# A change to a kernel

A Trainium2 kernel in raw Bass. Each change is traced through the code before it is run; then its result is given, and at the end why.

## The inputs

From the reference program:

~~~python
kernel_name = 'mk_macaron_d1_jaxref_r4_401141'
_drawn_inputs = setup_inputs
def setup_inputs(seed: int=0):
    np.random.seed(seed)
    _w = jnp.asarray
    def _L0_attn_setup():
        import jax, jax.numpy as jnp
        import numpy as np
        B, L, D, H = (2, 512, 256, 16)
        d = D // H
        key = jax.random.key(seed)
        ks = jax.random.split(key, 6)
        X = jax.random.normal(ks[0], (B, L, D), dtype=jnp.float32)
        scale = 0.02
        Wq = scale * jax.random.normal(ks[1], (D, D), dtype=jnp.float32)
        Wk = scale * jax.random.normal(ks[2], (D, D), dtype=jnp.float32)
        Wv = scale * jax.random.normal(ks[3], (D, D), dtype=jnp.float32)
        Wc = scale * jax.random.normal(ks[4], (D, D), dtype=jnp.float32)
        Ltri = scale * jax.random.normal(ks[5], (H, d, d), dtype=jnp.float32)
        return {'X': X, 'Wq': Wq, 'Wk': Wk, 'Wv': Wv, 'Wc': Wc, 'Ltri': Ltri}
    _L0_attn_in = _L0_attn_setup()
    def _L0_ffn_setup():
        import math
        import jax, jax.numpy as jnp
        import numpy as np
        TOP_K = 2
        CAP_FACTOR = 1.25
        CLAMP = 10000.0
        key = jax.random.key(seed)
        k1, k2, k3, k4, k5 = jax.random.split(key, 5)
        B, S, D, F, E = (4, 512, 256, 1024, 8)
        std = 0.02
        return {'x': jax.random.normal(k1, (B, S, D), dtype=jnp.float32), 'Wr': jax.random.normal(k2, (D, E), dtype=jnp.float32) * std, 'W1': jax.random.normal(k3, (E, D, F), dtype=jnp.float32) * std, 'W3': jax.random.normal(k4, (E, D, F), dtype=jnp.float32) * std, 'W2': jax.random.normal(k5, (E, F, D), dtype=jnp.float32) * std}
    _L0_ffn_in = _L0_ffn_setup()
    _d = {'L0_attn_X': _L0_attn_in['X'], 'L0_attn_Wq': _L0_attn_in['Wq'], 'L0_attn_Wk': _L0_attn_in['Wk'], 'L0_attn_Wv': _L0_attn_in['Wv'], 'L0_attn_Wc': _L0_attn_in['Wc'], 'L0_attn_Ltri': _L0_attn_in['Ltri'], 'L0_ffn_Wr': _L0_ffn_in['Wr'], 'L0_ffn_W1': _L0_ffn_in['W1'], 'L0_ffn_W3': _L0_ffn_in['W3'], 'L0_ffn_W2': _L0_ffn_in['W2']}
    _x0 = _d['L0_attn_X']
    _d['L0_attn_X'] = jax.random.normal(jax.random.fold_in(jax.random.key(seed), 1), (4, 2048, 256), dtype=_x0.dtype)
    del _x0
    return _d
def setup_inputs(seed=0):
    import zlib
    import numpy as np
    out = dict(_drawn_inputs(seed))
    spreads = {}
    factors = {'L0_attn_Wq': 3.036,
     'L0_attn_Wk': 2.973,
     'L0_attn_Wv': 3.026,
     'L0_attn_Wc': 2.998,
     'L0_attn_Ltri': 4.086,
     'L0_ffn_Wr': 12.063,
     'L0_ffn_W1': 3.937,
     'L0_ffn_W3': 3.898,
     'L0_ffn_W2': 3.884}
    for name, (base, spread) in spreads.items():
        noise = np.random.default_rng([zlib.crc32(name.encode()), seed]).standard_normal(out[name].shape)
        drawn = base * np.exp(spread * noise) if base else spread * noise
        out[name] = jnp.asarray(drawn.astype(out[name].dtype))
    for name, factor in factors.items():
        out[name] = (out[name] * factor).astype(out[name].dtype)
    return out
~~~

## The kernel

This version passes the check below. Parts that the changes do not touch are left out, as marked.

~~~python
from contextlib import ExitStack
import concourse.bass as bass
from concourse import mybir
F32 = mybir.dt.float32
F32R = mybir.dt.float32r
BF16 = mybir.dt.bfloat16
I32 = mybir.dt.int32
U32 = mybir.dt.uint32
ALU = mybir.AluOpType
ACT = mybir.ActivationFunctionType
AX_X = mybir.AxisListType.X
P = 128
T = 4 * 2048
D = 256
KD = D // P
E = 8
TOPK = 2
F = 1024
KF = F // P
CAP = -(-T * TOPK * 5 // (4 * E))
H = 16
HD = D // H
HH = P // HD
NC = 4
GT = NC * P
G = T // GT
GB = 2048 // GT
TS = 256
TPE = CAP // TS
# ... lines 30 to 34 left out
PIECE = WCOLS // PIECES
NR = 8
GR = T // (NR * P)
ROWS = T + TS
# ... lines 39 to 44 left out
def wait(eng, sem, value):
    if isinstance(value, int) and value <= 0:
        return
    eng.wait_ge(sem, value)
def wait_alone(eng, sem, value, passed):
    eng.wait_ge(sem, value)
    eng.sem_inc(passed, 1)
def mm3(pe, out, a, b, first, last):
    pe.matmul(out, a[0], b[0], start=first, stop=False)
    pe.matmul(out, a[0], b[1], start=False, stop=False)
    return pe.matmul(out, a[1], b[0], start=False, stop=last)
class Memory:
    def __init__(self, nc, ctx, prefix):
        self.nc, self.ctx, self.prefix = nc, ctx, prefix
    def sb(self, name, shape, dt=F32):
        return self.ctx.enter_context(self.nc.sbuf_tensor(self.prefix + name, shape, dt))
    def ps(self, name):
        return self.ctx.enter_context(self.nc.psum_tensor(self.prefix + name, [P, 512], F32))
    def sem(self, name):
        return self.ctx.enter_context(self.nc.semaphore(self.prefix + name))
def inverse_root(dve, y, seed, v):
# ... lines 66 to 69 left out
    for _ in range(3):
        s = seed.bitcast(F32)
        dve.tensor_tensor(s, y, y, ALU.mult)
        dve.drain()
        dve.scalar_tensor_tensor(s, s, -0.5, v, ALU.mult, ALU.mult)
        dve.drain()
        dve.scalar_tensor_tensor(y, s, 1.5, y, ALU.add, ALU.mult)
        dve.drain()
class Norm:
    def __init__(self, m, name, n):
        self.n = n
        self.stats = m.sb(name + "_stats", [P, n, 6])
        self.mv = m.sb(name + "_mv", [P, n, 2])
# ... lines 83 to 89 stand in the diff
        for c in range(self.n):
            dve.bn_aggr(self.mv[:, c, :], self.stats[:, c, :])
        dve.drain()
# ... lines 93 to 108 stand in the diff
        self.idx = m.sb("r_idx", [P, n, TOPK])
        self.oh = m.sb("r_oh", [P, n, TOPK, E])
        self.chosen = m.sb("r_chosen", [P, n, E], BF16)
        self.diff = m.sb("r_diff", [P, n])
        self.exp = m.sb("r_exp", [P, n])
        self.den = m.sb("r_den", [P, n])
        self.prob = m.sb("r_prob", [P, n, TOPK])
        self.pos = m.sb("r_pos", [P, n, E])
        self.ohpos = m.sb("r_ohpos", [P, n, TOPK, E])
        self.slotf = m.sb("r_slotf", [P, n, TOPK])
        self.slot = m.sb("r_slot", [P, n, TOPK], I32)
        self.row = m.sb("r_row", [P, n, TOPK], I32)
# ... lines 121 to 123 left out
        self.at = m.sb("r_at", [P, n, TOPK])
        self.entry = [m.sb(f"r_entry{b}", [P, n, TOPK, 2]) for b in range(bufs)]
        self.entry_at = [m.sb(f"r_entry_at{b}", [P, n, TOPK], I32) for b in range(bufs)]
        self.bufs = bufs
        self.more = m.sb("r_more", [P, E])
        self.seen = m.sb("r_seen", [P, E], BF16)
        self.xn_ready = m.sem("r_xn_ready")
        self.turned = m.sem("r_turned")
        self.xnT_ready = m.sem("r_xnT_ready")
        self.lg_made = m.sem("r_lg_made")
        self.diff_ready = m.sem("r_diff_ready")
        self.exp_ready = m.sem("r_exp_ready")
        self.chosen_ready = m.sem("r_chosen_ready")
        self.rank_made = m.sem("r_rank_made")
        self.rank_read = m.sem("r_rank_read")
        self.entry_ready = m.sem("r_entry_ready")
        self.entered = [m.sem(f"r_entered{b}") for b in range(bufs)]
        self.seen_ready = m.sem("r_seen_ready")
        self.count_made = m.sem("r_count_made")
# ... lines 143 to 146 left out
    def transposes(self, pe, g, xn):
        pe.wait_ge(self.xn_ready, g + 1)
        for b in range(self.n // 2):
            if b >= len(self.turn_banks):
                pe.wait_ge(self.xnT_ready, self.n // 2 * g + b + 1 - len(self.turn_banks))
            bank = self.turn_banks[b % len(self.turn_banks)]
            for c in range(2):
                for h in range(KD):
                    at = (h * 2 + c) * P
                    ins = pe.transpose(bank[:, at:at + P], xn[:, 2 * b + c, h * P:(h + 1) * P], self.k.ident[:])
            ins.then_inc(self.turned, 1)
# ... lines 158 to 163 left out
    def logits(self, pe, g):
        pe.wait_ge(self.xnT_ready, self.n // 2 * (g + 1))
        for c in range(self.n):
            at = self.LG_AT + c * E
            for h in range(KD):
                ins = pe.matmul(self.lg_bank[:, at:at + E], self.xnT[:, h, c * P:(c + 1) * P], self.k.wr[:, h, :],
                                start=(h == 0), stop=(h == KD - 1))
        ins.then_inc(self.lg_made, 1)
    def choose(self, dve, g):
        n = self.n
        dve.wait_ge(self.lg_made, g + 1)
        dve.tensor_scalar(self.lg[:], self.lg_bank[:, self.LG_AT:self.LG_AT + n * E].rearrange("p (c e) -> p c e", c=n),
                          -CLAMP, CLAMP, ALU.max, ALU.min)
        dve.drain()
        for c in range(n):
            dve.max(self.top[:, c, :], self.lg[:, c, :])
        dve.drain()
        dve.tensor_tensor(self.diff[:], self.top[:, :, 1], self.top[:, :, 0], ALU.subtract).then_inc(self.diff_ready, 1)
        for c in range(n):
            dve.max_index(self.topi[:, c, :], self.top[:, c, :], self.lg[:, c, :])
        dve.drain()
        dve.tensor_copy(self.idx[:], self.topi[:, :, 0:TOPK])
        dve.drain()
        dve.tensor_tensor(self.oh[:], self.k.expert[:].unsqueeze(1).unsqueeze(1).broadcast_to([P, n, TOPK, E]),
                          self.idx[:].unsqueeze(3).broadcast_to([P, n, TOPK, E]), ALU.is_equal)
        dve.drain()
        dve.tensor_tensor(self.chosen[:], self.oh[:, :, 0, :], self.oh[:, :, 1, :],
                          ALU.add).then_inc(self.chosen_ready, 1)
# ... lines 192 to 196 left out
    def ranks(self, pe, g):
        n, out = self.n, self.rank_out()
        pe.wait_ge(self.chosen_ready, g + 1)
# ... lines 200 to 206 left out
    def place(self, dve, g, b, entered):
        n, entry, entry_at = self.n, self.entry[b], self.entry_at[b]
        dve.wait_ge(self.rank_made, g + 1)
        dve.tensor_tensor(self.pos[:], self.rank_out(),
                          self.k.region[:].unsqueeze(1).broadcast_to([P, n, E]), ALU.add).then_inc(self.rank_read, 1)
        dve.tensor_reduce(self.more[:], self.chosen[:].rearrange("p c e -> p e c"), AX_X, ALU.add)
        dve.drain()
        dve.tensor_tensor(self.seen[:], self.seen[:], self.more[:], ALU.add).then_inc(self.seen_ready, 1)
# ... lines 215 to 230 left out
        wait(dve, self.entered[b], entered)
        token = self.k.token[:].rearrange("p (g c) -> p g c", c=n)
        token = token[:, g] if isinstance(g, int) else token[:, bass.ds(g, 1)].rearrange("p o c -> p (o c)")
        dve.tensor_copy(entry[:, :, :, 0].bitcast(I32), token.unsqueeze(2).broadcast_to([P, n, TOPK]))
        dve.tensor_scalar(entry[:, :, :, 1], self.prob[:], 0.5, None, ALU.mult)
        dve.drain()
        dve.tensor_tensor(entry_at[:], self.at[:], self.drop[:], ALU.add).then_inc(self.entry_ready, 1)
    def enter(self, pool, g, b):
        wait_alone(pool, self.entry_ready, g + 1, self.k.passed)
        for c in range(self.n):
            for j in range(TOPK):
                pool.indirect_dma_start(
                    self.table, bass.IndirectOffsetOnAxis(ap=self.entry_at[b][:, c, j:j + 1], axis=0),
                    self.entry[b][:, c, j, :], None,
                    bounds_check=SLOTS - 1, oob_is_err=False).then_inc(self.entered[b], 16)
# ... lines 246 to 256 stand in the diff
        dve.drain()
        dve.tensor_scalar(cnti, cnti, TS.bit_length() - 1, None, ALU.logical_shift_right)
        dve.drain()
        dve.tensor_scalar(cnt, cnti, 1.0, None, ALU.max)
        dve.drain()
        dve.tensor_copy(ntile[:], cnt)
        dve.tensor_tensor_scan(scan, cnt, zero, 0.0, ALU.add, ALU.add)
        dve.memset(first_tile[:, 0:1], 0.0)
        dve.drain()
        dve.tensor_copy(first_tile[:, 1:E + 1], scan)
class Setup:
    def __init__(self, m, k, inputs, bank_b, bank_m):
        self.k, self.inputs, self.pb, self.pm = k, inputs, bank_b, bank_m
        self.raw_qk = m.sb("su_raw_qk", [P, KD, 2 * D])
        self.raw_vk = m.sb("su_raw_vk", [P, KD, 2 * D])
        self.wc = m.sb("su_wc", [P, KD, D])
        self.lt = m.sb("su_lt", [P, KD, HD])
        self.low = m.sb("su_low", [P, P])
        self.lbd = m.sb("su_lbd", [P, KD, P])
        self.bbd = m.sb("su_bbd", [P, KD, P])
        self.wr_loaded, self.loads = m.sem("su_wr_loaded"), m.sem("su_loads")
        self.masks0, self.masks = m.sem("su_masks0"), m.sem("su_masks")
        self.split, self.tri_ready = m.sem("su_split"), m.sem("su_tri_ready")
        self.bbd_made, self.bbd_ready = m.sem("su_bbd_made"), m.sem("su_bbd_ready")
        self.fold_made = m.sem("su_fold_made")
    def load_router(self, q):
        q.dma_start(self.k.wr[:], self.inputs["wr"].rearrange("(k p) n -> p k n", p=P)).then_inc(self.wr_loaded, 16)
    def load(self, q):
        inputs, loads = self.inputs, self.loads
        def by_k(w):
            return w.rearrange("(k p) n -> p k n", p=P)
        q.dma_start(self.raw_qk[:, :, 0:D], by_k(inputs["wqT"])).then_inc(loads, 16)
        q.dma_start(self.raw_qk[:, :, D:2 * D], by_k(inputs["wkT"])).then_inc(loads, 16)
        q.dma_start(self.raw_vk[:, :, 0:D], by_k(inputs["wvT"])).then_inc(loads, 16)
        q.dma_start(self.raw_vk[:, :, D:2 * D], by_k(inputs["wkT"])).then_inc(loads, 16)
        q.dma_start(self.wc[:], by_k(inputs["wcT"])).then_inc(loads, 16)
        q.dma_start(self.lt[:], inputs["ltriT"].rearrange("(a h) k e -> (h k) a e", a=KD)).then_inc(loads, 16)
    def make_masks(self, pool):
# ... lines 295 to 304 left out
        pool.memset(k.ones[:], 1.0).then_inc(masks0, 1)
# ... lines 306 to 355 left out
    def fold_heads(self, pe):
        pe.wait_ge(self.tri_ready, KD)
        for a in range(KD):
            ins = pe.matmul(self.pb[:, a * P:(a + 1) * P], self.lbd[:, a, :], self.lbd[:, a, :], start=True, stop=True)
        ins.then_inc(self.bbd_made, 1)
        pe.wait_ge(self.bbd_ready, 1)
        for a in range(KD):
            ins = pe.matmul(self.pm[:, a * D:(a + 1) * D], self.bbd[:, a, :], self.wc[:, a, :], start=True, stop=True)
# ... lines 364 to 366 left out
def load_expert(sp, w, e, raw, raw_loaded, n):
    w1, w3, w2 = w
    pick = (lambda t: t[e]) if isinstance(e, int) else (lambda t: t[bass.ds(e, 1)].rearrange("o a b -> (o a) b"))
    for q in range(PIECES):
        wait(sp, raw_loaded[q % 2], 16 * (PIECES // 2 * n + q // 2))
        if q * PIECE < W2AT:
            kk, col = divmod(q * PIECE, 2 * F)
            src = pick(w1 if col < F else w3)[kk * P:(kk + 1) * P, col % F:col % F + PIECE]
# ... lines 375 to 391 left out
        xn = [m.sb(f"xn{s}", [P, NR, D]) for s in range(2)]
        zeros = m.sb("zeros", [P, D])
        unfilled = m.sb("unfilled", [P, SCOLS, 2])
        turn_banks = [m.ps(f"turn{i}") for i in range(4)]
# ... lines 396 to 398 left out
        x_loaded = [m.sem(f"x_loaded{s}") for s in range(2)]
# ... lines 400 to 405 left out
        x_g, x1_g, xn_g = (t[0:T, :].rearrange("(g c p) d -> g p c d", p=P, c=NR) for t in (x_in, x1_out, xn_out))
        def group(t, g):
            return t[g] if isinstance(g, int) else t[bass.ds(g, 1)].rearrange("o p c d -> p (o c) d")
# ... lines 409 to 417 left out
                def load(g, s):
                    sp.dma_start(xin[s][:], group(x_g, g)).then_inc(x_loaded[s], 16)
# ... lines 420 to 445 left out
                def step(g, s, i):
                    act.wait_ge(x_loaded[s], 16 * i + 16)
                    act.dma_start(group(x1_g, g), xin[s][:]).then_inc(x_copied[s], 16)
                    r.keep_xnT(act, g)
                    act.dma_start(group(xn_g, g), xn[s][:]).then_inc(xn_stored[s], 16)
                    r.weigh(act, g)
                    if isinstance(g, int) and g == 0:
                        su.high_parts(act)
# ... lines 454 to 466 left out
                def step(g, s, i, last=False):
                    r.choose(dve, g)
                    r.place(dve, g, s, 16 * NR * TOPK * i)
                    if not last:
                        ln(g + 2, s, i + 1)
                    if isinstance(g, int) and g == 0:
                        su.low_parts(dve)
# ... lines 474 to 502 left out
                def step(g, s, i):
                    r.transposes(pe, g, xn[s])
                    wait(pe, r.chosen_ready, g)
                    r.logits(pe, g)
                    wait(pe, r.rank_read, g)
                    r.ranks(pe, g)
# ... lines 509 to 517 left out
def expert_phase(nc, k, name, xn, acc, table, w, slot_a, raw, raw_loaded, tiles, loaded):
    ntile, first_tile = tiles
    with ExitStack() as ctx:
# ... lines 521 to 538 left out
        psy = m.ctx.enter_context(nc.psum_tensor(name + "psy", [P, 2, 512], F32))
# ... lines 540 to 543 left out
        x_loaded = m.sem("x_loaded")
# ... lines 545 to 570 left out
        with nc.Block() as block:
# ... lines 572 to 637 left out
            def _(pe):
                pe.nop().then_inc(x_turned, 1)
                pe.nop().then_inc(y_made, 1)
                def turn(n_loaded):
                    pe.wait_ge(x_loaded, n_loaded)
                    for half in range(KD):
                        for sub in range(2):
                            at = half * TS + sub * P
                            ins = pe.transpose(psx[:, at:at + P], xrow[:, sub, half * P:(half + 1) * P], k.ident[:])
                    ins.then_inc(x_turned, 1)
                def tile(e, s, t, g):
                    hi, lo = slots[s]
                    def wt(at):
                        return hi[:, at:at + P], lo[:, at:at + P]
                    def w2t(f):
                        at = W2AT + f * D
# ... lines 654 to 657 left out
                    for j in range(FJ):
                        pe.wait_ge(hid_ready, 4 * g + j + 1)
                        for fi in range(2):
                            f = 2 * j + fi
                            for ps, base in ((ps1[j % 2], 0), (ps3[j % 2], F)):
                                for kk in range(KD):
                                    ins = mm3(pe, ps[:, fi * TS:(fi + 1) * TS], wt(kk * 2 * F + base + f * P),
# ... lines 665 to 668 left out
                    for j in range(FJ):
                        pe.wait_ge(h_ready, 4 * g + j + 1)
                        for fi in range(2):
                            f = 2 * j + fi
                            for sub in range(2):
                                at = f * TS + sub * P
                                ins = mm3(pe, psy[:, sub, 0:D], (h[0][:, at:at + P], h[1][:, at:at + P]), w2t(f),
# ... lines 676 to 682 left out
            def _(act):
# ... lines 684 to 686 left out
                def high_x(n):
                    act.wait_ge(x_turned, n)
                    act.activation(xT[0][:], psx[:].rearrange("p (k t) -> p k t", k=KD), ACT.Copy).then_inc(x_high, 1)
                def tile(e, s, t, g):
                    if first_of(t):
                        act.wait_ge(y_made, g + 1)
                    for j in range(FJ):
# ... lines 694 to 697 left out
                        act.activation(h[0][:, j * 512:(j + 1) * 512], hid[:, j % 2, :], ACT.Copy).then_inc(h_high, 1)
# ... lines 699 to 707 left out
                    for sub in range(2):
                        ins = act.activation(yrow[:, sub, :], psy[:, sub, 0:D], ACT.Copy, scale=y_weight[:, sub:sub + 1])
                    ins.then_inc(y_kept, 1)
# ... lines 711 to 716 left out
            def _(dve):
                dve.nop().then_inc(hid_ready, 2)
                dve.nop().then_inc(w_low, PIECES)
                def low_w(e, s, q):
                    dve.wait_ge(w_high, PIECES * e + q + 1)
                    dve.tensor_tensor(piece(slots[1 - s][1], q), piece(raw, q), piece(slots[1 - s][0], q).bitcast(F32),
                                      ALU.subtract).then_inc(w_low, 1)
                def low_x(n):
                    dve.wait_ge(x_high, n)
                    dve.tensor_tensor(xT[1][:], psx[:].rearrange("p (k t) -> p k t", k=KD), xT[0][:].bitcast(F32),
                                      ALU.subtract).then_inc(x_ready, 1)
                def tile(e, s, t, g):
                    for j in range(FJ):
                        dve.wait_ge(gated, 4 * g + j + 1)
                        dve.tensor_tensor(hid[:, j % 2, :], ps3[j % 2][:], gate[:, j % 2, :],
                                          ALU.mult).then_inc(hid_ready, 1)
                        dve.wait_ge(h_high, 4 * g + j + 1)
                        at = slice(j * 512, (j + 1) * 512)
                        dve.tensor_tensor(h[1][:, at], hid[:, j % 2, :], h[0][:, at].bitcast(F32),
                                          ALU.subtract).then_inc(h_ready, 1)
                        if first_of(t):
                            for q in with_pair[j]:
                                low_w(e, s, q)
                    low_x(g + 2)
                    if first_of(t):
                        for q in range(before_y[0], PIECES):
                            low_w(e, s, q)
                low_x(1)
                experts(dve, tile)
def middle_phase(nc, k, x1_in, xn_out, x2_out, table, tiles_out):
    ntile, first_tile = tiles_out
# ... lines 748 to 778 stand in the diff
        sc_made = m.sem("sc_made")
        prob_ready = m.sem("prob_ready")
        kv_made = m.sem("kv_made")
        state_ready = m.sem("state_ready")
        fresh = m.sem("fresh")
        y_made = m.sem("y_made")
        y_high = m.sem("y_high")
        y_ready = m.sem("y_ready")
        o_made = m.sem("o_made")
        x2_ready = m.sem("x2_ready")
        x2_stored = m.sem("x2_stored")
        xn2_stored = m.sem("xn2_stored")
        vzero = m.sem("vzero")
# ... lines 792 to 801 stand in the diff
            step(1, False, False)
            with eng.Fori(2, G - 1) as g:
                step(g, False, False)
            step(G - 1, False, True)
        with nc.Block() as block:
# ... lines 807 to 827 stand in the diff
                sp.wait_ge(x2_stored, 16 * G)
                sp.wait_ge(xn2_stored, 16 * G)
# ... lines 830 to 850 stand in the diff
            def _(pe):
                def turn(g):
                    pe.wait_ge(xn_ready, g + 1)
                    for b in range(2):
                        for c in range(2):
                            for h in range(KD):
                                at = (h * 2 + c) * P
                                ins = pe.transpose(wide[b][:, at:at + P], xn[:, 2 * b + c, h * P:(h + 1) * P], k.ident[:])
                        ins.then_inc(turned, 1)
                def project_qk(g):
# ... lines 861 to 867 stand in the diff
                                      (xT[0][:, kk, :], xT[1][:, kk, :]), kk == 0, kk == KD - 1)
                        ins.then_inc(qk_made, 1)
                def project_vk(g, c):
                    wait(pe, vk_kept, 2 * (NC * g + c))
                    rows = slice(c * P, (c + 1) * P)
                    for kk in range(KD):
                        ins = mm3(pe, vk[:], (xT[0][:, kk, rows], xT[1][:, kk, rows]),
                                  (k.wvk[0][:, kk, :], k.wvk[1][:, kk, :]), kk == 0, kk == KD - 1)
                    ins.then_inc(vk_made, 1)
# ... lines 877 to 890 stand in the diff
                def update_state(g, c):
                    pe.wait_ge(vk_kept, 2 * (NC * g + c + 1))
                    wait(pe, state_ready, NC * g + c)
                    for half in range(KD):
                        ins = pe.matmul(kv[:, half * P:(half + 1) * P], kt[c % 2][:, half * P:(half + 1) * P],
                                        vdiag(c, half), start=True, stop=True)
                    ins.then_inc(kv_made, 1)
                def attend(g, c):
                    wait(pe, state_ready, NC * g + c)
                    if c == 0:
                        pe.wait_ge(fresh, g + 1)
                    wait(pe, y_ready, NC * g + c)
                    for half in range(KD):
                        out = yt[:, half * P:(half + 1) * P]
                        pe.matmul(out, state[c % 2][:, half, :], qT[:, half, c * P:(c + 1) * P], start=True, stop=False)
                        for hh in range(HH):
                            h = half * HH + hh
                            if hh % 4 == 0:
                                pe.wait_ge(prob_ready, 16 * g + 4 * c + h // 4 + 1)
                            ins = pe.matmul(out, vpad[c % 2][:, h * P:(h + 1) * P], prob[c % 2][:, h, :],
                                            start=False, stop=(hh == HH - 1))
                        ins.then_inc(y_made, 1)
                def project_out(g, c):
                    pe.wait_ge(y_ready, NC * g + c + 1)
                    wait(pe, x2_ready, NC * g + c)
                    for half in range(KD):
                        ins = mm3(pe, op[:, 0:D], (yT[0][:, half, :], yT[1][:, half, :]),
# ... lines 918 to 945 stand in the diff
            @block.scalar
            def _(act):
                def keep_vk(g, c):
                    act.wait_ge(vk_made, NC * g + c + 1)
                    wait(act, y_made, KD * (NC * g + c - 1))
                    dst = vpad[c % 2]
                    for half in range(KD):
                        at = half * HH * P
                        ins = act.activation(
                            dst[:, at:at + HH * VSTEP].rearrange("p (h x) -> p h x", x=VSTEP)[:, :, 0:HD],
# ... lines 956 to 971 stand in the diff
                        act.activation(yT[0][:], yt[:, 0:KD * P].rearrange("p (a t) -> p a t", a=KD),
                                       ACT.Copy).then_inc(y_high, 1)
                        if c < NC - 1:
# ... lines 975 to 984 stand in the diff
            def _(dve):
                def mask(g, c):
                    wait(dve, y_made, KD * (NC * g + c - 1))
                    for q in range(4):
                        dve.wait_ge(sc_made, 16 * g + 4 * c + q + 1)
                        dve.tensor_tensor(prob[c % 2][:, 4 * q:4 * q + 4, :],
                                          sc[q % 2][:].rearrange("p (h t) -> p h t", h=4),
                                          k.causal[:].unsqueeze(1).broadcast_to([P, 4, P]), ALU.mult).then_inc(prob_ready, 1)
                def advance(g, c):
                    dve.wait_ge(kv_made, NC * g + c + 1)
                    dve.tensor_tensor(update[:], kv[:, 0:KD * P].rearrange("p (a t) -> p a t", a=KD),
                                      k.same_head[:].unsqueeze(1).broadcast_to([P, KD, P]), ALU.mult)
                    dve.drain()
                    wait(dve, y_made, KD * (NC * g + c))
                    dve.tensor_tensor(state[(c + 1) % 2][:], state[c % 2][:], update[:], ALU.add).then_inc(state_ready, 1)
                def low_y(g, c):
                    dve.wait_ge(y_high, NC * g + c + 1)
                    dve.tensor_tensor(yT[1][:], yt[:, 0:KD * P].rearrange("p (a t) -> p a t", a=KD),
# ... lines 1003 to 1048 stand in the diff
class Constants:
    def __init__(self, m, wr_dram):
        self.wr_dram = wr_dram
        self.ident = m.sb("ident", [P, P])
        self.before = m.sb("before", [P, P], BF16)
        self.ones = m.sb("ones", [P, P], BF16)
        self.causal = m.sb("causal", [P, P])
        self.heads = m.sb("heads", [P, HH])
        self.same_head = m.sb("same_head", [P, P])
        self.expert_i = m.sb("expert_i", [P, E], I32)
        self.region_i = m.sb("region_i", [P, E], I32)
        self.later_i = m.sb("later_i", [P, G // GB, GB], I32)
        self.token = m.sb("token", [P, T // P], I32)
        self.spare = m.sb("spare", [P, TS // P], I32)
        self.expert = m.sb("expert", [P, E])
        self.region = m.sb("region", [P, E])
        self.later = m.sb("later", [P, G])
        self.passed = m.sem("passed")
        self.wr = m.sb("wr", [P, KD, E])
        self.wqk = [m.sb(f"wqk{i}", [P, KD, 2 * D], F32R) for i in range(2)]
        self.wvk = [m.sb(f"wvk{i}", [P, KD, 2 * D], F32R) for i in range(2)]
        self.fold = [m.sb(f"fold{i}", [P, KD, D], F32R) for i in range(2)]
def macaron(nc, x, wqT, wkT, wvT, wcT, ltriT, wr, w1, w3, w2, out):
    xn = nc.dram_tensor("normed_rows", (ROWS, D), F32).ap()
    x1 = nc.dram_tensor("x1", (ROWS, D), F32).ap()
    tables = [nc.dram_tensor(f"table{i}", (SLOTS, 2), F32).ap() for i in range(2)]
    weights = (w1, w3, w2)
    with ExitStack() as ctx:
# ... lines 1077 to 1082 left out
        with ExitStack() as early:
            raw = early.enter_context(nc.sbuf_tensor("raw1", [P, WCOLS], F32))
# ... lines 1085 to 1087 left out
        with ExitStack() as late:
            raw = late.enter_context(nc.sbuf_tensor("raw2", [P, WCOLS], F32))
# ... lines 1090 to 1112 left out
~~~

## The check

Each version is built for the chip and then run in the instruction-level simulator with its race detector on. The run must end, and the outputs must be finite and agree with the reference within bounds. A version can fail by a data race, a semaphore race, a deadlock, NaN or inf, wrong values, a read of memory that it has not written, or a refusal by the build. The simulator fills memory that was never written with NaN and refuses most reads of bytes that still belong to an earlier tile.

## Change 1, to the kernel above

~~~diff
--- before.py
+++ after.py
@@ -83,7 +83,8 @@
         self.var = m.sb(name + "_var", [P, n])
         self.rstd = m.sb(name + "_rstd", [P, n])
         self.seed = m.sb(name + "_seed", [P, n], I32)
-    def run(self, dve, src, dst, done):
+        self.shift = m.sb(name + "_shift", [P, n])
+    def deviation(self, dve, src):
         for c in range(self.n):
             dve.bn_stats(self.stats[:, c, :], src(c))
         dve.drain()
@@ -93,16 +94,26 @@
         dve.tensor_scalar(self.var[:], self.mv[:, :, 1], EPS, None, ALU.add)
         dve.drain()
         inverse_root(dve, self.rstd[:], self.seed[:], self.var[:])
+    def measure(self, dve, src, done):
+        self.deviation(dve, src)
+        dve.scalar_tensor_tensor(self.shift[:], self.mv[:, :, 0], -1.0, self.rstd[:], ALU.mult, ALU.mult).then_inc(done, 1)
+    def apply(self, act, src, dst, done):
+        for c in range(self.n):
+            ins = act.activation(dst[:, c, :], src(c), ACT.Identity, scale=self.rstd[:, c:c + 1],
+                                 bias=self.shift[:, c:c + 1])
+        ins.then_inc(done, 1)
+    def run(self, dve, src, dst, done):
+        self.deviation(dve, src)
         for c in range(self.n):
             ins = dve.tensor_scalar(dst[:, c, :], src(c), self.mv[:, c, 0:1], self.rstd[:, c:c + 1],
                                     ALU.subtract, ALU.mult)
         ins.then_inc(done, 1)
 class Router:
-    LG_AT, RANK_AT = 0, 128
-    def __init__(self, m, k, n, turn_banks, lg_bank, rank_bank, table, bufs):
+    def __init__(self, m, k, n, turn_banks, lg_bank, rank_bank, table, bufs, xnT=None, at=0):
         self.k, self.n, self.table = k, n, table
         self.turn_banks, self.lg_bank, self.rank_bank = turn_banks, lg_bank, rank_bank
-        self.xnT = m.sb("r_xnT", [P, KD, n * P])
+        self.LG_AT, self.RANK_AT = at, at + n * E
+        self.xnT = m.sb("r_xnT", [P, KD, n * P]) if xnT is None else xnT
         self.lg = m.sb("r_lg", [P, n, E])
         self.top = m.sb("r_top", [P, n, 8])
         self.topi = m.sb("r_topi", [P, n, 8], U32)
@@ -246,11 +257,11 @@
     def count(self, pe, groups):
         pe.wait_ge(self.seen_ready, groups + 1)
         pe.wait_ge(self.rank_read, groups)
-        pe.matmul(self.rank_bank[:, 0:E], self.k.ones[:], self.seen[:], start=True, stop=True).then_inc(self.count_made, 1)
+        pe.matmul(self.rank_bank[:, self.RANK_AT:self.RANK_AT + E], self.k.ones[:], self.seen[:], start=True, stop=True).then_inc(self.count_made, 1)
     def tiles(self, dve, ntile, first_tile):
         cnt, cnti, scan, zero = self.lg[:, 0, :], self.topi[:, 0, :].bitcast(I32), self.lg[:, 1, :], self.lg[:, 2, :]
         dve.wait_ge(self.count_made, 1)
-        dve.tensor_scalar(cnt, self.rank_bank[:, 0:E], float(CAP), float(TS - 1), ALU.min, ALU.add)
+        dve.tensor_scalar(cnt, self.rank_bank[:, self.RANK_AT:self.RANK_AT + E], float(CAP), float(TS - 1), ALU.min, ALU.add)
         dve.memset(zero, 0.0)
         dve.drain()
         dve.tensor_copy(cnti, cnt)
@@ -748,31 +759,34 @@
     with ExitStack() as ctx:
         m = Memory(nc, ctx, "mi_")
         x1 = m.sb("x1", [P, 2, NC, D])
-        xn = m.sb("xn", [P, NC, D])
+        shared = m.sb("xn", [P, NC * D])
+        xn = shared[:].rearrange("p (c d) -> p c d", c=NC)
         xT = [m.sb("xT_hi", [P, KD, GT], F32R), m.sb("xT_lo", [P, KD, GT], F32R)]
         qT = m.sb("qT", [P, KD, GT])
-        kT = m.sb("kT", [P, KD, GT])
-        qx = [m.sb(f"qx{b}", [P, KD, HH, P]) for b in range(2)]
+        qkT = [m.sb("qkT_hi", [P, 2 * KD, GT], F32R), m.sb("qkT_lo", [P, 2 * KD, GT], F32R)]
+        qx = [[m.sb(f"qx{b}_{part}", [P, KD, HH, P], F32R) for part in ("hi", "lo")] for b in range(2)]
         vpad = [m.sb(f"vpad{b}", [P, KD * HH * P + P]) for b in range(2)]
         kt = [m.sb(f"kt{b}", [P, D]) for b in range(2)]
         prob = [m.sb(f"prob{b}", [P, H, P]) for b in range(2)]
         state = [m.sb(f"state{b}", [P, KD, P]) for b in range(2)]
         update = m.sb("update", [P, KD, P])
         yT = [m.sb("yT_hi", [P, KD, P], F32R), m.sb("yT_lo", [P, KD, P], F32R)]
-        x2 = m.sb("x2", [P, NC, D])
         xn2 = m.sb("xn2", [P, NC, D])
         sc = [m.ps("sc0"), m.ps("sc1")]
         wide = [m.ps("wide0"), m.ps("wide1")]
         vk, yt, kv, op = m.ps("vk"), m.ps("yt"), m.ps("kv"), m.ps("op")
         norm1, norm2 = Norm(m, "n1", NC), Norm(m, "n2", NC)
-        r = Router(m, k, NC, wide, wide[1], wide[1], table, 1)
+        r = Router(m, k, NC, wide, op, op, table, 1, xnT=shared[:].rearrange("p (h t) -> p h t", h=KD), at=D)
         x_loaded = m.sem("x_loaded")
+        norm1_ready = m.sem("norm1_ready")
         xn_ready = m.sem("xn_ready")
+        norm2_ready = m.sem("norm2_ready")
         turned = m.sem("turned")
         x_high = m.sem("x_high")
         xT_ready = m.sem("xT_ready")
         qk_made = m.sem("qk_made")
-        qk_kept = m.sem("qk_kept")
+        qk_high = m.sem("qk_high")
+        qk_low = m.sem("qk_low")
         qx_ready = m.sem("qx_ready")
         vk_made = m.sem("vk_made")
         vk_kept = m.sem("vk_kept")
@@ -792,10 +806,11 @@
         x1_g, x2_g, xn_g = (t[0:T, :].rearrange("(g c p) d -> g p c d", p=P, c=NC) for t in (x1_in, x2_out, xn_out))
         def group(t, g):
             return t[g] if isinstance(g, int) else t[bass.ds(g, 1)].rearrange("o p c d -> p (o c) d")
-        def slot(g):
-            return g % 2
-        def x1_of(g, c):
-            s = slot(g)
+        def rows_of(g):
+            s = g % 2
+            return x1[:, s] if isinstance(s, int) else x1[:, bass.ds(s, 1)].rearrange("p o c d -> p (o c) d")
+        def chunk_of(g, c):
+            s = g % 2
             return x1[:, s, c, :] if isinstance(s, int) else x1[:, bass.ds(s, 1), c, :].rearrange("p o d -> p (o d)")
         def rounds(eng, step):
             step(0, True, False)
@@ -807,21 +822,21 @@
             @block.sync
             def _(sp):
                 def load(g):
-                    s = slot(g)
-                    dst = x1[:, s] if isinstance(s, int) else x1[:, bass.ds(s, 1)].rearrange("p o c d -> p (o c) d")
-                    sp.dma_start(dst, group(x1_g, g)).then_inc(x_loaded, 16)
+                    sp.dma_start(rows_of(g), group(x1_g, g)).then_inc(x_loaded, 16)
                 def store_xn2(g):
                     wait_alone(sp, r.xn_ready, g + 1, k.passed)
                     sp.dma_start(group(xn_g, g), xn2[:]).then_inc(xn2_stored, 16)
                 def step(g, first, last):
-                    if not last:
-                        wait_alone(sp, xn_ready, g + 1, k.passed)
-                        wait(sp, x2_ready, NC * g)
-                        load(g + 1)
                     if not first:
                         store_xn2(g - 1)
-                    sp.wait_ge(x2_ready, NC * g + NC)
-                    sp.dma_start(group(x2_g, g), x2[:]).then_inc(x2_stored, 16)
+                    if not last:
+                        if first:
+                            wait_alone(sp, norm1_ready, 1, k.passed)
+                        else:
+                            wait_alone(sp, x2_stored, 16 * g, k.passed)
+                        load(g + 1)
+                    wait_alone(sp, x2_ready, NC * g + NC, k.passed)
+                    sp.dma_start(group(x2_g, g), rows_of(g)).then_inc(x2_stored, 16)
                 load(0)
                 rounds(sp, step)
                 store_xn2(G - 1)
@@ -830,21 +845,28 @@
             @block.gpsimd
             def _(pool):
                 def set_out(g, c):
-                    wait(pool, sc_made, 16 * g + 4 * c - 4)
+                    wait(pool, sc_made, 4 * (NC * g + c - 1))
                     for half in range(KD):
-                        pool.wait_ge(qk_kept, 2 * KD * g + half + 1)
-                        pool.tensor_tensor(qx[c % 2][:, half],
-                                           qT[:, half, c * P:(c + 1) * P].unsqueeze(1).broadcast_to([P, HH, P]),
-                                           k.heads[:].unsqueeze(2).broadcast_to([P, HH, P]),
-                                           ALU.mult).then_inc(qx_ready, 1)
+                        pool.wait_ge(qk_high, 2 * KD * g + half + 1)
+                        pool.wait_ge(qk_low, 2 * KD * g + half + 1)
+                        for part in range(2):
+                            ins = pool.tensor_tensor(
+                                qx[c % 2][part][:, half],
+                                qkT[part][:, half, c * P:(c + 1) * P].bitcast(F32).unsqueeze(1).broadcast_to([P, HH, P]),
+                                k.heads[:].unsqueeze(2).broadcast_to([P, HH, P]), ALU.mult)
+                        ins.then_inc(qx_ready, 1)
                 def step(g, first, last):
-                    for c in range(NC):
+                    for c in range(1, NC):
                         set_out(g, c)
-                    if not first:
-                        r.enter(pool, g - 1, 0)
+                    if not (isinstance(g, int) and g < 2):
+                        r.enter(pool, g - 2, 0)
+                    if not last:
+                        set_out(g + 1, 0)
                 pool.memset(vpad[0][:], 0.0).then_inc(vzero, 1)
                 pool.memset(vpad[1][:], 0.0).then_inc(vzero, 1)
+                set_out(0, 0)
                 rounds(pool, step)
+                r.enter(pool, G - 2, 0)
                 r.enter(pool, G - 1, 0)
                 pool.wait_ge(r.entered[0], 16 * NC * TOPK * G)
             @block.tensor
@@ -861,7 +883,8 @@
                     pe.wait_ge(xT_ready, 2 * g + 2)
                     for n in range(2 * KD):
                         if n >= 2:
-                            pe.wait_ge(qk_kept, 2 * KD * g + n - 1)
+                            pe.wait_ge(qk_high, 2 * KD * g + n - 1)
+                            pe.wait_ge(qk_low, 2 * KD * g + n - 1)
                         for kk in range(KD):
                             cols = slice(n * P, (n + 1) * P)
                             ins = mm3(pe, wide[n % 2][:], (k.wqk[0][:, kk, cols], k.wqk[1][:, kk, cols]),
@@ -877,14 +900,15 @@
                 def scores(g, c):
                     for q in range(4):
                         half, u = q // 2, 16 * g + 4 * c + q
-                        if c == 0:
-                            pe.wait_ge(qk_kept, 2 * KD * g + KD + half + 1)
+                        if c == 0 and q % 2 == 0:
+                            pe.wait_ge(qk_high, 2 * KD * g + KD + half + 1)
+                            pe.wait_ge(qk_low, 2 * KD * g + KD + half + 1)
                         if q % 2 == 0:
                             pe.wait_ge(qx_ready, KD * (NC * g + c) + half + 1)
                         wait(pe, prob_ready, u - 1)
-                        pe.matmul(sc[q % 2][:], kT[:, half, c * P:(c + 1) * P],
-                                  qx[c % 2][:, half, (q % 2) * 4:(q % 2) * 4 + 4, :],
-                                  start=True, stop=True).then_inc(sc_made, 1)
+                        heads = slice((q % 2) * 4, (q % 2) * 4 + 4)
+                        mm3(pe, sc[q % 2][:], [t[:, KD + half, c * P:(c + 1) * P] for t in qkT],
+                            [t[:, half, heads, :] for t in qx[c % 2]], True, True).then_inc(sc_made, 1)
                 def vdiag(c, half):
                     at = half * HH * P
                     return vpad[c % 2][:, at:at + HH * VSTEP].rearrange("p (h x) -> p h x", x=VSTEP)[:, :, 0:HD]
@@ -918,28 +942,38 @@
                                   (k.fold[0][:, half, :], k.fold[1][:, half, :]), half == 0, half == KD - 1)
                     ins.then_inc(o_made, 1)
                 def step(g, first, last):
-                    turn(g)
-                    project_qk(g)
                     project_vk(g, 0)
                     scores(g, 0)
                     for c in range(NC):
                         update_state(g, c)
-                        if c == 3 and not first:
+                        if not first and c == 1:
+                            pe.wait_ge(x2_ready, NC * g + c)
+                            r.logits(pe, g - 1)
+                        if not first and c == 2:
+                            pe.wait_ge(x2_ready, NC * g + c)
                             r.ranks(pe, g - 1)
                         attend(g, c)
+                        if not first and c == 1:
+                            pe.wait_ge(r.chosen_ready, g)
+                        if not first and c == 2:
+                            pe.wait_ge(r.rank_read, g)
+                        if not last and c == 3:
+                            project_qk(g + 1)
                         if c < NC - 1:
                             project_vk(g, c + 1)
                             scores(g, c + 1)
                         project_out(g, c)
                         if not first and c == 0:
-                            pe.wait_ge(qk_kept, 2 * KD * g + 2 * KD)
+                            pe.wait_ge(qk_high, 2 * KD * (g + 1))
+                            pe.wait_ge(qk_low, 2 * KD * (g + 1))
                             r.transposes(pe, g - 1, xn2)
-                        if not first and c == 1:
-                            r.logits(pe, g - 1)
-                    if not first:
-                        pe.wait_ge(r.rank_read, g)
+                        if not last and c == 2:
+                            turn(g + 1)
+                turn(0)
+                project_qk(0)
                 rounds(pe, step)
                 r.transposes(pe, G - 1, xn2)
+                pe.wait_ge(x2_ready, NC * G)
                 r.logits(pe, G - 1)
                 r.ranks(pe, G - 1)
                 r.count(pe, G)
@@ -956,16 +990,29 @@
                             vk[:, half * P:(half + 1) * P].rearrange("p (h e) -> p h e", e=HD), ACT.Copy)
                     ins.then_inc(vk_kept, 1)
                     act.activation(kt[c % 2][:], vk[:, D:2 * D], ACT.Copy).then_inc(vk_kept, 1)
-                def step(g, first, last):
+                def high_x(g):
                     for b in range(2):
                         act.wait_ge(turned, 2 * g + b + 1)
                         act.activation(xT[0][:, :, b * 2 * P:(b + 1) * 2 * P],
                                        wide[b][:].rearrange("p (h t) -> p h t", h=KD), ACT.Copy).then_inc(x_high, 1)
+                def high_qk(g):
                     for n in range(2 * KD):
                         act.wait_ge(qk_made, 2 * KD * g + n + 1)
-                        dst = (qT, kT)[n // KD]
-                        act.activation(dst[:, n % KD, :], wide[n % 2][:], ACT.Copy).then_inc(qk_kept, 1)
+                        ins = act.activation(qkT[0][:, n, :], wide[n % 2][:], ACT.Copy)
+                        if n < KD:
+                            ins = act.activation(qT[:, n, :], wide[n % 2][:], ACT.Copy)
+                        ins.then_inc(qk_high, 1)
+                def norm_x1(g):
+                    act.wait_ge(norm1_ready, g + 1)
+                    norm1.apply(act, lambda c: chunk_of(g, c), xn, xn_ready)
+                def norm_x2(g):
+                    act.wait_ge(norm2_ready, g + 1)
+                    wait(act, xn2_stored, 16 * g)
+                    norm2.apply(act, lambda c: chunk_of(g, c), xn2, r.xn_ready)
+                def step(g, first, last):
                     keep_vk(g, 0)
+                    if not first:
+                        norm_x2(g - 1)
                     for c in range(NC):
                         act.wait_ge(y_made, KD * (NC * g + c + 1))
                         wait(act, o_made, NC * g + c)
@@ -975,10 +1022,21 @@
                             keep_vk(g, c + 1)
                         if not first and c == 0:
                             r.keep_xnT(act, g - 1)
+                        if not last and c == 1:
+                            wait(act, r.lg_made, g)
+                            norm_x1(g + 1)
                         if not first and c == 2:
                             r.weigh(act, g - 1)
+                        if not last and c == 2:
+                            high_x(g + 1)
+                        if not last and c == 3:
+                            high_qk(g + 1)
+                norm_x1(0)
+                high_x(0)
+                high_qk(0)
                 act.wait_ge(vzero, 2)
                 rounds(act, step)
+                norm_x2(G - 1)
                 r.keep_xnT(act, G - 1)
                 r.weigh(act, G - 1)
             @block.vector
@@ -1003,46 +1061,57 @@
                                       yT[0][:].bitcast(F32), ALU.subtract).then_inc(y_ready, 1)
                 def add_out(g, c):
                     dve.wait_ge(o_made, NC * g + c + 1)
-                    if c == 0:
-                        wait(dve, x2_stored, 16 * g)
-                    dve.tensor_tensor(x2[:, c, :], op[:, 0:D], x1_of(g, c), ALU.add).then_inc(x2_ready, 1)
-                def place(g):
-                    r.place(dve, g, 0, 16 * NC * TOPK * g)
-                def normed1(g):
-                    dve.wait_ge(x_loaded, 16 * g + 16)
-                    norm1.run(dve, lambda cc: x1_of(g, cc), xn, xn_ready)
-                def step(g, first, last):
+                    dve.tensor_tensor(chunk_of(g, c), op[:, 0:D], chunk_of(g, c), ALU.add).then_inc(x2_ready, 1)
+                def low_x(g):
                     for b in range(2):
                         dve.wait_ge(x_high, 2 * g + b + 1)
                         cols = slice(b * 2 * P, (b + 1) * 2 * P)
                         dve.tensor_tensor(xT[1][:, :, cols], wide[b][:].rearrange("p (h t) -> p h t", h=KD),
                                           xT[0][:, :, cols].bitcast(F32), ALU.subtract).then_inc(xT_ready, 1)
+                def low_qk(g):
+                    for n in range(2 * KD):
+                        dve.wait_ge(qk_high, 2 * KD * g + n + 1)
+                        dve.tensor_tensor(qkT[1][:, n, :], wide[n % 2][:], qkT[0][:, n, :].bitcast(F32),
+                                          ALU.subtract).then_inc(qk_low, 1)
+                def measure_x1(g):
+                    dve.wait_ge(x_loaded, 16 * g + 16)
+                    wait(dve, xn_ready, g)
+                    norm1.measure(dve, lambda c: chunk_of(g, c), norm1_ready)
+                def measure_x2(g):
+                    dve.wait_ge(x2_ready, NC * g + NC)
+                    wait(dve, r.xn_ready, g)
+                    norm2.measure(dve, lambda c: chunk_of(g, c), norm2_ready)
+                def place(g):
+                    r.place(dve, g, 0, 16 * NC * TOPK * g)
+                def step(g, first, last):
                     at = slice(g, g + 1) if isinstance(g, int) else bass.ds(g, 1)
                     dve.tensor_scalar(state[0][:], state[0][:], k.later[:, at], None, ALU.mult).then_inc(fresh, 1)
                     mask(g, 0)
                     if not first:
-                        normed2(g)
+                        measure_x2(g - 1)
                     for c in range(NC):
                         advance(g, c)
-                        if c == 3 and not first:
+                        if not first and c == 1:
+                            r.choose(dve, g - 1)
+                        if not first and c == 2:
                             place(g - 1)
                         low_y(g, c)
+                        if not last and c == 3:
+                            low_qk(g + 1)
                         if c < NC - 1:
                             mask(g, c + 1)
                         add_out(g, c)
-                        if c == 1 and not last:
-                            normed1(g + 1)
-                        if c == 2 and not first:
-                            r.choose(dve, g - 1)
-                def normed2(g):
-                    dve.wait_ge(x2_ready, NC * g)
-                    wait(dve, xn2_stored, 16 * (g - 1))
-                    norm2.run(dve, lambda c: x2[:, c, :], xn2, r.xn_ready)
+                        if not last and c == 0:
+                            measure_x1(g + 1)
+                        if not last and c == 2:
+                            low_x(g + 1)
                 dve.memset(state[0][:], 0.0)
                 r.start(dve)
-                normed1(0)
+                measure_x1(0)
+                low_x(0)
+                low_qk(0)
                 rounds(dve, step)
-                normed2(G)
+                measure_x2(G - 1)
                 r.choose(dve, G - 1)
                 place(G - 1)
                 r.tiles(dve, ntile, first_tile)
~~~

### Trace

1. Hunks, in order.
 - Norm: new `shift` [P,n]; `run` is split into `deviation`, `measure` (DVE) and `apply` (ACT Identity with scale and bias).
 - Router: `LG_AT`, `RANK_AT` become `at`, `at+n*E`; `xnT` may be passed in.
 - `count`/`tiles`: the count moves to `RANK_AT`.
 - Middle buffers: `xn` and `xnT` share 1024 columns; `kT` and `x2` go; `qkT` hi/lo and four F32R `qx` come; the router uses bank `op` at column 256. New semaphores: `norm1_ready`, `norm2_ready`, `qk_high`, `qk_low`.
 - `rows_of`/`chunk_of`: x1 slot g%2.
 - SP: store and load reordered; x2 is stored from x1.
 - Pool: two-part `set_out`, chunk 0 one step ahead, `enter` delayed to g-2.
 - PE: `turn`/`project_qk` of g+1 move into step g; three-pass scores; router work moved.
 - ACT and DVE: matching moves, in-place `add_out`.

2. Router columns. Middle: n=4, logits at op 256..287, ranks at 288..319, `project_out` at 0..255; all disjoint. Route phase: n=8, logits 0..63, ranks 64..127. `count` writes 8 columns at `RANK_AT` and `tiles` reads the same slice. `count` waits `rank_read`, so the rank data is spent. Consistent.

3. Does any engine read bank op while PE writes it? Step g: `project_out(g,0)`, then at c=1 `pe.wait_ge(x2_ready, NC * g + c)` = 4g+1, meaning `add_out(g,0)` has read op. Logits(g-1) follow, then `attend` (bank yt), then `pe.wait_ge(r.chosen_ready, g)`. `choose` reads op at its first instruction and raises chosen_ready at its end, so `project_out(g,1)` cannot overlap it. At c=2: wait 4g+2, ranks, attend, `pe.wait_ge(r.rank_read, g)`, raised by the op-reading add in `place`. At c=3, `project_out` waits x2_ready 4g+3. Tail: wait 4G, logits, then ranks behind chosen_ready. The Trainium skill's PSUM page says a start clears has_written bits of the whole bank, not data; PE completes in order, and the printed groups are closed before another opens. Most of `ranks` is left out. No collision in what is printed.

4. Shared xn/xnT. ACT writes xnT in `keep_xnT(g-1)` at c=0; logits(g-1) read it at c=1; `norm_x1(g+1)` overwrites after `wait(act, r.lg_made, g)`, g groups being 0..g-1. PE `turn(g+1)` reads after xn_ready g+2; ACT `high_x(g+1)` waits turned up to 2g+4, and only then, in step g+1, does `keep_xnT(g)` overwrite. Step 0: norm_x1(1) follows high_x(0), which waited turned 2. Last step: no lg_made wait, but ACT waits y_made of `attend(G-1,3)`, later on PE than logits(G-2), before keep_xnT(G-1). Both directions are ordered.

5. Wide banks. Writers: turn, project_qk, router transposes. `project_qk(g+1)` begins after xT_ready 2g+4, so both readers of turn are done; n=2 waits qk_high and qk_low 4(g+1)+1. Transposes(g-1) follow waits on both at 4(g+1), which project_qk(g) reaches. `turn(g+1)` follows logits(g-1), which waited xnT_ready 2g. In step 0 it follows scores(0,0), which waited 4 on both. `low_qk` reads only after qk_high, so ACT and DVE do not read one bank together.

6. Overwriting xT, qT and qkT early. `high_x(g+1)` waits `turned`, and `turn(g+1)` is issued after project_vk(g,3); ACT has also waited vk_made 4g+4 in keep_vk(g,3). `high_qk(g+1)` waits qk_made from project_qk(g+1), placed after attend(g,3) and scores(g,3). Pool's reads for chunk 3 precede its qx_ready, which scores(g,3) waited for. Closed by `qk_made`.

7. x1 slots. Could load(g+1) overwrite rows still in use in slot (g-1)%2? SP first runs `store_xn2(g-1)`, waiting r.xn_ready g, so `measure_x2(g-1)` and its apply have read the rows; then x2_stored 16g covers the DMA read. For g=1: xn_ready 1, x2_stored 16, load(2) into slot 0. For load(1), norm1_ready 1 means load(0) landed, so no two loads share `x_loaded` in flight. load(2) follows measure_x2(0), itself after measure_x1(1) saw 32. The DMA page's warning about shared semaphores is respected. `add_out(g,c)` overwrites after apply(g): xn_ready, turn, turned, x_high, low_x on DVE. xn2: `wait(act, xn2_stored, 16 * g)` guards the rewrite, and keep_xnT saw the transposes.

8. Norm statistics. `measure_x1(g+1)` waits xn_ready g+1 before reusing rstd and shift; `measure_x2(g)` waits r.xn_ready g. inverse_root ends in a drain before `shift`; done is raised on the shift write. ACT's [P,1] scale and bias are legal pointer operands. -mean*rstd + x*rstd equals the old form apart from rounding.

9. DVE state[0]: is advance(g,3)'s write seen by the next step's scaling, with low_x no longer between? low_y(g,3) comes after it and raises y_ready; project_out waits that; add_out waits o_made 4g+4. That loop returns to DVE before `fresh`.

10. Pool. set_out(g,c) waits sc_made 4(4g+c-1), i.e. chunk 4g+c-2, the previous user of the slot. Order (0,0),(0,1).. matches qx_ready 2(4g+c)+half+1. Enters: loop g=2..14 gives 0..12, step 15 gives 13, tail 14 and 15: sixteen in all.

11. Deadlock? DVE `place(g-1)` at c=2 waits entered 128(g-1), so enter(g-2), behind set_out(g,3), which needs sc_made through scores(g,1), at PE c=0. For g=1 the wait is 0. Place also plausibly needs `weigh(g-1)` (lines left out): ACT c=2 first needs attend(g,2) and vk_made 4g+4; PE gives the latter after rank_read g, raised by place's first add. attend(g,2) needs low_y(g,1) and mask(g,2), both before place. Tail place(15) needs enter(14), issued after rounds with entry_ready 15. No cycle.

12. At c=0, DVE measure_x1(g+1) waits load(g+1); SP needs r.xn_ready g (ACT, from measure_x2(g-1), earlier on DVE) and the store of g-1. At c=3, project_qk(g+1) needs high_qk/low_qk; ACT and DVE reach them after yT and low_y of attend(g,3), issued earlier. project_out(g,3) needs low_y only. Startup: measure_x1(0), norm_x1(0), turn(0), high_x(0), low_x(0), project_qk(0), then set_out(0,0). It flows.

13. Legality. Pool reads SBUF only. Scores use F32R on both sides, each produced by an instruction writing an F32R tile; hi times a head mask loses nothing if the mask is 0/1 (its fill is left out). 512 columns fit a bank. Whether the builder accepts an F32R Pool output is not shown in the printed code; the Trainium skill does not say.

14. Space. Growth: qkT 16 + qx 16 KiB - kT 4 - x2 4 - xnT 4 = 20 KiB. Main middle buffers are about 116 KiB, constants about 22. Which weight buffers are live during the middle phase is in left-out lines, so the total cannot be formed. Separate raw1 and raw2 suggest that raw may be freed around it. This stays a risk.

15. Weighing: no failure found. The riskiest new access is xn sharing bytes with xnT, closed by `wait(act, r.lg_made, g)` and `turned`; next is the router in bank op, closed by chosen_ready and rank_read. Residual doubt is space and the Pool F32R output. The forecast is a pass.

Verdict before the run: it passes the check (chance of passing: 77 in 100).

### Result

The version passed the check.

## Why change 1 passed

A near version failed with a data race:

~~~text
PsumBankConflict: PSUM bank conflict (core 0): DVE READ(mi_kv) and the earlier PE WRITE(mi_kv) both use PSUM bank 6, partitions 0-31, and nothing orders them: the earlier instruction is PE instruction #10721 and engine DVE is only synchronized with PE instructions through #10713.
Prior Instruction I-4166 :  PE Matmult out=[dt.float32@mi_kv_set+280:[[512, 128], [1, 8]]] in=[dt.float32@c_wr_set+8:[[16, 128], [1, 8]], dt.float32@mi_xn_set+896:[[1024, 128], [1, 128]]] start_tensor_calc=False stop_tensor_calc=True tile_size=(128, 128) tile_position=(0, 0)  update:S[mi_r_lg_made]++1
[cut]
~~~

From that version to this one:

~~~diff
--- before.py
+++ after.py
@@ -777,5 +777,5 @@
         vk, yt, kv, op = m.ps("vk"), m.ps("yt"), m.ps("kv"), m.ps("op")
         norm1, norm2 = Norm(m, "n1", NC), Norm(m, "n2", NC)
-        r = Router(m, k, NC, wide, kv, kv, table, 1, xnT=shared[:].rearrange("p (h t) -> p h t", h=KD), at=KD * P)
+        r = Router(m, k, NC, wide, op, op, table, 1, xnT=shared[:].rearrange("p (h t) -> p h t", h=KD), at=D)
         x_loaded = m.sem("x_loaded")
         norm1_ready = m.sem("norm1_ready")
@@ -948,8 +948,14 @@
                         update_state(g, c)
                         if not first and c == 1:
+                            pe.wait_ge(x2_ready, NC * g + c)
                             r.logits(pe, g - 1)
                         if not first and c == 2:
+                            pe.wait_ge(x2_ready, NC * g + c)
                             r.ranks(pe, g - 1)
                         attend(g, c)
+                        if not first and c == 1:
+                            pe.wait_ge(r.chosen_ready, g)
+                        if not first and c == 2:
+                            pe.wait_ge(r.rank_read, g)
                         if not last and c == 3:
                             project_qk(g + 1)
@@ -968,4 +974,5 @@
                 rounds(pe, step)
                 r.transposes(pe, G - 1, xn2)
+                pe.wait_ge(x2_ready, NC * G)
                 r.logits(pe, G - 1)
                 r.ranks(pe, G - 1)
@@ -1085,4 +1092,8 @@
                     for c in range(NC):
                         advance(g, c)
+                        if not first and c == 1:
+                            r.choose(dve, g - 1)
+                        if not first and c == 2:
+                            place(g - 1)
                         low_y(g, c)
                         if not last and c == 3:
@@ -1093,8 +1104,4 @@
                         if not last and c == 0:
                             measure_x1(g + 1)
-                        if not first and c == 1:
-                            r.choose(dve, g - 1)
-                        if not first and c == 2:
-                            place(g - 1)
                         if not last and c == 2:
                             low_x(g + 1)
~~~

The easiest place to break was the router's move into bank `op`. `project_out` writes columns 0..255 there and DVE's `add_out` and `choose` read it, and disjoint columns give no protection. The rule comes from the PSUM skill page and the message: two engines must not use one bank and quadrant unordered.

`pe.wait_ge(x2_ready, NC * g + c)` holds logits and ranks until `add_out` has read `op`. `pe.wait_ge(r.chosen_ready, g)` and `pe.wait_ge(r.rank_read, g)` hold `project_out` until the router's reads are over.

The near version put the router in `kv`. Its message names a logits matmul: column 280 is 256 + 3*8, and it raises `mi_r_lg_made`. The DVE reader is cut off. It is likely `advance(g, 1)`, whose read of `kv` waits only on `kv_made` from `update_state(g, 1)`. Logits issue 4*2 = 8 matmuls, which fits the gap from #10713 to #10721. Nothing held them until `advance` had read `kv`.

Moving `choose` and `place` ahead of `low_y` lets the new PE waits end. After `add_out` they would need a `project_out` that stands behind those waits (not run).

On a chip. No chip run of this version is shown, and a pass in the simulator leaves that open.

The trace in hindsight. The forecast was right. Step 3 decided it, with the `x2_ready`, `chosen_ready` and `rank_read` waits around bank `op`. No step's conclusion proves false, but step 12's "`project_out(g,3)` needs low_y only" leaves out its wait on `x2_ready` 4g+3, which step 3 names and the earlier `add_out(g,2)` meets. The recount agrees on sixteen enters, a wait for 128(g-1) on `entered`, 20 KiB of growth and about 116 KiB of middle buffers.

Step 15 ranked the shared `xn` bytes first and `op` second; the near run failed on the router's bank. The pass settles step 14's space doubt and step 13's doubt about a Pool output in F32R, for the build and simulator. Steps 3, 11 and 14 rested partly on left-out lines: `ranks`, the rest of `place`, and the live weight buffers.

To carry over. When small matmul outputs move into a PSUM bank that another engine reads, check that each PE write waits for that engine's last read of the whole bank, and that those reads do not themselves sit behind the waiting PE work.
